# A change to a kernel

A Trainium2 kernel in raw Bass. Each change is traced through the code before it is run; then its result is given, and at the end why.

## The inputs

From the reference program:

~~~python
kernel_name = 'mk_adaln_attn_ffn_d1_seqx_r8_a2a8ef'
~~~

The reference program's inputs, by name, type and shape:

~~~text
x: float32 [64, 32, 512]
itok_B_0_15: int32 [64]
itok_B_2_6: int32 [64]
L0_cond_weights: float32 [16, 32, 32]
L0_attn_qkv_w: float32 [12288, 512]
L0_attn_out_w: float32 [512, 4096]
L0_attn_gate_w: float32 [4096, 512]
L0_attn_norm_w: float32 [4096]
L0_cond2_W_gate: float32 [1376, 512]
L0_cond2_W_up: float32 [1376, 512]
L0_cond2_W_down: float32 [512, 1376]
L0_cond2_A_gate: float32 [1, 16, 16, 512]
L0_cond2_B_gate: float32 [1, 16, 1376, 16]
L0_cond2_A_up: float32 [1, 16, 16, 512]
L0_cond2_B_up: float32 [1, 16, 1376, 16]
L0_cond2_A_down: float32 [1, 16, 16, 1376]
L0_cond2_B_down: float32 [1, 16, 512, 16]
L0_ffn_weight_real: float32 [512, 512]
L0_ffn_bias: float32 [512]
~~~

## The kernel

This version passes the check below. Parts that the changes do not touch are left out, as marked.

~~~python
from contextlib import ExitStack
import numpy as np
import concourse.bass as bass
from concourse import mybir
F32 = mybir.dt.float32
F32R = mybir.dt.float32r
I32 = mybir.dt.int32
U32 = mybir.dt.uint32
ALU = mybir.AluOpType
ACT = mybir.ActivationFunctionType
P = 128
BATCH, SEQ, HID = 64, 32, 512
TOK = BATCH * SEQ
KH = HID // P
NT = 512
NC = TOK // NT
TILES = TOK // P
TPC = NT // P
# ... lines 19 to 25 stand in the diff
HD = HEADS * D
# ... lines 27 to 39 stand in the diff
def ck(c):
# ... lines 41 to 48 stand in the diff
        def sb(name, shape, dt=F32, scope=ctx):
            return scope.enter_context(nc.sbuf_tensor(name, shape, dt))
        banks = [ctx.enter_context(nc.psum_tensor(f"bank{n}", [P, NT], F32)) for n in range(8)]
        bank_q, bank_k, bank_g, bank_v, bank_s, bank_o, bank_x0, bank_x1 = banks
# ... lines 53 to 68 stand in the diff
        aidx = sb("aidx", [P, NG], U32)
        ones = sb("ones", [P, P])
        ident = sb("ident", [P, P])
        bias_sb = sb("bias_sb", [P, KH])
        alpha = sb("alpha", [P, KH])
        att = ExitStack()
# ... lines 75 to 87 left out
        qt = sb("qt", [P, NT], F32, att)
        kt = sb("kt", [P, NT], F32, att)
        vt = sb("vt", [P, TILES, 2 * D], F32, att)
        tg = sb("tg", [P, NT], F32, att)
        sq = sb("sq", [P, NT], F32, att)
        t1 = sb("t1", [P, NT], F32, att)
        go_hi = sb("go_hi", [P, NT], F32R, att)
# ... lines 95 to 124 stand in the diff
        ld_w = [sem(f"ld_w{p}") for p in range(4)]
        ld_v = sem("ld_v")
        ld_m = [sem(f"ld_m{p}") for p in range(2)]
        idx_done, mixw_zero, mixw_done = sem("idx_done"), sem("mixw_zero"), sem("mixw_done")
        mix_done, mix_hi, mix_lo = sem("mix_done"), sem("mix_hi"), sem("mix_lo")
        acc_zero = sem("acc_zero")
        wh_done, wl_done, vh_done, vl_done = sem("wh_done"), sem("wl_done"), sem("vh_done"), sem("vl_done")
        q_done, k_done, g_done, v_done = sem("q_done"), sem("k_done"), sem("g_done"), sem("v_done")
        s_done, o_done, out_done = sem("s_done"), sem("o_done"), sem("out_done")
        q_sil, k_sil, v_sil, g_tanh, sq_done = sem("q_sil"), sem("k_sil"), sem("v_sil"), sem("g_tanh"), sem("sq_done")
        s_masked, t1_done, goh_done, go_done = sem("s_masked"), sem("t1_done"), sem("goh_done"), sem("go_done")
# ... lines 136 to 153 stand in the diff
        def bank_mix(n):
            return banks[n] if n < KH else [bank_o, bank_x0, bank_x1][(n - KH) % 3]
        x_tiles = acc[:, :, :].rearrange("p k (a n) -> p (k a) n", n=HID)
        def three(pe, dst, w_h, w_l, x_h, x_l, first, last):
            pe.matmul(dst, w_h, x_h, start=first, stop=False)
            pe.matmul(dst, w_h, x_l, start=False, stop=False)
            return pe.matmul(dst, w_l, x_h, start=False, stop=last)
        block = ctx.enter_context(nc.Block())
        @block.sync
        def _(sp):
            sp.dma_start(cidx[:, :], cond_idx).then_inc(ld_small, 16)
            sp.dma_start(const[:, :], consts).then_inc(ld_small, 16)
            def load_x(c):
                at = slice(c * TPC, (c + 1) * TPC)
                sp.dma_start(x_tiles[:, at, :], x_tok[:, at, :]).then_inc(ld_x[c], 16)
            load_x(0)
            sp.dma_start(raw_v[:, :, :], v_w[0]).then_inc(ld_v, 16)
            for p in range(4):
                sp.dma_start(raw[:, p, :], head_w[0, p]).then_inc(ld_w[p], 16)
# ... lines 173 to 179 stand in the diff
            def load_head(n):
                for p in range(4):
                    sp.wait_ge(wl_done, 4 * n + p - 3)
                    sp.dma_start(raw[:, p, :], head_w[bass.ds(n, 1), p].rearrange("a p n -> p (a n)")
                                 ).then_inc(ld_w[p], 16)
            load_head(1)
            with sp.Fori(1, HEADS // 2) as m:
                sp.wait_ge(vl_done, 2 * m)
                sp.dma_start(raw_v[:, :, :], v_w[bass.ds(m, 1)].rearrange("a p k n -> p (a k) n")
                             ).then_inc(ld_v, 16)
                load_head(2 * m)
                load_head(2 * m + 1)
            sp.wait_ge(out_acc, 4 * LAST)
# ... lines 193 to 209 stand in the diff
                sp.dma_start(out[o, :, ck(c)], res[:, n % 4, :]).then_inc(stored[n % 4], 16)
            for r in range(4):
                sp.wait_ge(stored[r], 16 * NC * KH // 4)
        @block.gpsimd
        def _(pool):
            pool.wait_ge(idx_done, 1)
            for t in range(TILES):
                pool.indirect_dma_start(gath[:, t, :], None, cond_w,
                                        bass.IndirectOffsetOnAxis(ap=gidx[:, t:t + 1], axis=0)
                                        ).then_inc(ld_gath[t // TPC], 16)
            pool.memset(ones[:, :], 1.0).then_inc(ones_set, 1)
            pool.memset(sq_acc[:, :], 0.0).then_inc(acc_zero, 1)
# ... lines 222 to 226 left out
            pool.wait_ge(mix_done, NC * KH)
            for c in range(NC):
                pool.memset(acc[:, :, ck(c)], 0.0).then_inc(acc_zero, 1)
            with pool.Fori(1, HEADS // 2) as m:
# ... lines 231 to 233 left out
            def gather_a(g):
                if g >= 2:
                    pool.wait_ge(at_done, g - 1)
# ... lines 237 to 247 stand in the diff
                                   ALU.subtract).then_inc(x1_lo, 1)
            pool.wait_ge(ridx_done, 3)
            pool.wait_ge(out_acc, 4 * LAST)
            pool.memset(fstep[:, :], 2 * CONDS * RANK).then_inc(fidx_done, 1)
            gather_a(0)
# ... lines 253 to 260 stand in the diff
                    gather_a(2 * c + 3)
            pool.wait_ge(x1_lo, NC)
# ... lines 263 to 282 stand in the diff
                pe.wait_ge(ld_x[c], 16)
                pe.wait_ge(mixw_done, 4 * (c + 1))
                for k in range(KH):
# ... lines 286 to 288 left out
                    for t in range(TPC):
                        mm = pe.matmul(bank_mix(n)[:, col(t)], x_tiles[:, c * TPC + t, col(k)],
                                       mixw[:, c * TPC + t, :], start=True, stop=True)
                    mm.then_inc(mix_done, 1)
            def project(par, part, c, dst, done):
                for k in range(KH):
                    mm = three(pe, dst[:, :], w_hi[par][:, part, col(k)], w_lo[par][:, part, col(k)],
                               hx_hi[:, k, ck(c)], hx_lo[:, k, ck(c)], k == 0, k == KH - 1)
                mm.then_inc(done, 1)
            def project_v(c, half):
                for t in range(2 * half, 2 * half + 2):
                    at = col(c * TPC + t)
                    for k in range(KH):
                        mm = three(pe, bank_v[:, col(t % 2, 2 * D)], hx_hi[:, k, at], hx_lo[:, k, at],
                                   v_hi[:, k, :], v_lo[:, k, :], k == 0, k == KH - 1)
                mm.then_inc(v_done, 1)
            def attend(u, v, par, c):
                pe.wait_ge(s_masked, u + 1)
                pe.wait_ge(v_sil, 2 * v)
                wait(pe, t1_done, u)
                wait(pe, sq_done, u)
                for t in range(TPC):
                    mm = pe.matmul(bank_o[:, col(t)], vt[:, c * TPC + t, col(par)], sm[:, col(t)],
# ... lines 312 to 321 left out
            def unit(i, j):
                u, c, par, h, m = 8 * i + j, j % 4, j // 4 % 2, 2 * i + j // 4, i + j // 8
                bc, bpar, bh, bm = (j - 1) % 4, (j - 1) // 4 % 2, 2 * i + (j - 1) // 4, i + (j - 1) // 8
# ... lines 325 to 354 left out
                for t in range(TPC):
                    mm = pe.matmul(bank_s[:, col(t)], kt[:, col(t)], qt[:, col(t)], start=True, stop=True)
# ... lines 357 to 365 left out
            pe.wait_ge(mix_lo, NC * KH)
# ... lines 367 to 370 left out
            def sum_squares(c):
                pe.wait_ge(sq_added, LAST + c + 1)
                wait(pe, ms_done, c)
# ... lines 374 to 380 left out
            attend(UNITS - 1, 4 * (HEADS // 2), 1, NC - 1)
            def transpose_a(g):
                pe.wait_ge(ld_ag[g % 2], 16 * (g // 2) + 16)
                wait(pe, at_copied, 2 * g)
                for m in range(2):
                    for k in range(KH):
                        mm = pe.transpose(banks[m][:, col(k)], ag[:, g % 2, col(KH * m + k)], ident[:, :])
# ... lines 388 to 394 stand in the diff
            for g in range(NG):
                if g == 2:
                    for n in range(4):
                        project_out(UNITS - 1, 1, n)
                    sum_squares(NC - 1)
                if g + 1 < NG:
                    transpose_a(g + 1)
                pe.wait_ge(at_copied, 2 * g + 2)
                pe.wait_ge(x1_done, g // GPC + 1)
                if g >= 2:
                    pe.wait_ge(rank_masked, g - 1)
                for m in range(2):
                    for k in range(KH):
# ... lines 408 to 487 stand in the diff
                    n = KH * c + o
                    if n >= 4:
                        pe.wait_ge(res_act, n - 3)
                    for k in range(KH):
                        pe.matmul(banks[4 + n % 4][:, :], sgn[:, k, col(o)], y_hi[:, c % 2, k, :],
                                  start=(k == 0), stop=False)
                        mm = pe.matmul(banks[4 + n % 4][:, :], sgn[:, k, col(o)], y_lo[:, c % 2, k, :],
# ... lines 495 to 501 stand in the diff
        @block.scalar
        def _(act):
            def head_hi(n, p, par):
                act.wait_ge(ld_w[p], 16 * n + 16)
                act.activation(w_hi[par][:, p, :], raw[:, p, :], ACT.Copy).then_inc(wh_done, 1)
            def v_hi_half(m, half):
                if half == 0:
                    act.wait_ge(ld_v, 16 * m + 16)
                at = slice(2 * half, 2 * half + 2)
                act.activation(v_hi[:, at, :], raw_v[:, at, :], ACT.Copy).then_inc(vh_done, 1)
# ... lines 512 to 516 left out
            def silu_v(u_v, c, half):
                act.wait_ge(v_done, 2 * u_v + half + 1)
                act.activation(vt[:, c * TPC + 2 * half:c * TPC + 2 * half + 2, :],
                               bank_v[:, :].rearrange("p (t n) -> p t n", t=2), ACT.Silu).then_inc(v_sil, 1)
            def square(u):
                act.wait_ge(o_done, u + 1)
                wait(act, sq_added, u)
# ... lines 524 to 560 left out
            def x1_his(c):
                act.wait_ge(x1_done, c + 1)
                act.activation(hx_hi[:, :, ck(c)], acc[:, :, ck(c)], ACT.Copy).then_inc(x1_hi, 1)
# ... lines 564 to 588 left out
            copy_at(7)
            def ffn_hi(f, p, par):
# ... lines 591 to 624 stand in the diff
                    act.wait_ge(y_done, n + 1)
                    if c >= 2 and o == 0:
                        act.wait_ge(lin_done, KH * (c - 1))
                    act.activation(y_hi[:, c % 2, o, :], acc[:, o, ck(c)], ACT.Copy).then_inc(yh_done, 1)
            y_his(0)
            for c in range(NC):
# ... lines 631 to 637 stand in the diff
                    if n >= 4:
                        act.wait_ge(stored[n % 4], 16 * (n // 4))
                    act.activation(res[:, n % 4, :], banks[4 + n % 4][:, :], ACT.Identity,
                                   scale=alpha[:, o:o + 1], bias=bias_sb[:, o:o + 1]).then_inc(res_act, 1)
        @block.vector
        def _(dve):
            dve.wait_ge(ld_small, 32)
            dve.tensor_scalar(gidx[:, :], cidx[:, :], float(SEQ), const[:, 0:1], ALU.mult, ALU.add
                              ).then_inc(idx_done, 1)
            dve.memset(mixw[:, :, :], 0.0).then_inc(mixw_zero, 1)
            def head_lo(n, p, par):
                dve.wait_ge(wh_done, 4 * n + p + 1)
                dve.tensor_tensor(w_lo[par][:, p, :], raw[:, p, :], w_hi[par][:, p, :].bitcast(F32),
                                  ALU.subtract).then_inc(wl_done, 1)
            def v_lo_half(m, half):
                dve.wait_ge(vh_done, 2 * m + half + 1)
                at = slice(2 * half, 2 * half + 2)
                dve.tensor_tensor(v_lo[:, at, :], raw_v[:, at, :], v_hi[:, at, :].bitcast(F32),
                                  ALU.subtract).then_inc(vl_done, 1)
            def mixing_weights(c):
                ts = slice(c * TPC, (c + 1) * TPC)
                dve.wait_ge(ld_gath[c], 16 * TPC)
                for b in range(4):
                    rows = slice(SEQ * b, SEQ * (b + 1))
                    dve.tensor_copy(mixw[rows, ts, rows], gath[rows, ts, :]).then_inc(mixw_done, 1)
# ... lines 663 to 696 left out
            def add_out(u, c, n):
                dve.wait_ge(out_done, 4 * u + n + 1)
                dve.tensor_tensor(acc[:, n, ck(c)], acc[:, n, ck(c)], bank_out[n % 2][:, :], ALU.add
                                  ).then_inc(out_acc, 1)
            def unit(i, j, ahead=True, extra=None):
                u, c, par, h, m = 8 * i + j, j % 4, j // 4 % 2, 2 * i + j // 4, i + j // 8
                bc, bpar = (j - 1) % 4, (j - 1) // 4 % 2
# ... lines 704 to 717 left out
                if j > 0:
                    add_out(u - 1, bc, 2)
                    add_out(u - 1, bc, 3)
            unit(0, 0)
            for c in range(1, NC):
                mix_los(c)
# ... lines 724 to 741 stand in the diff
            def mean(c):
                at = sq_acc[:, ck(c)]
                dve.wait_ge(ss_done, c + 1)
                dve.tensor_scalar(at, bank_v[:, :], 4.0 / HD, EPS, ALU.mult, ALU.add).then_inc(ms_done, 1)
                dve.wait_ge(ms_done, c + 1)
                dve.reciprocal(at, at).then_inc(rec_done, 1)
            def norm(c):
                at = acc[:, :, ck(c)]
                dve.wait_ge(rstd_done, c + 1)
                dve.tensor_tensor(at, at, sq_acc[:, ck(c)].unsqueeze(1).to_broadcast([P, KH, NT]),
                                  ALU.mult).then_inc(nrm_done, 1)
                dve.wait_ge(nrm_done, c + 1)
                dve.wait_ge(ld_xt[c], 16)
# ... lines 755 to 763 stand in the diff
                     extra={6: lambda: norm(0), 7: lambda: norm(1)}.get(j))
                if j in (5, 6):
                    mean(j - 5)
            gate_o(UNITS - 1, 1, NC - 1)
            mask_ranks(0)
            mask_ranks(1)
            for n in range(4):
                add_out(UNITS - 1, NC - 1, n)
            mean(2)
            norm(2)
            mask_ranks(2)
# ... lines 775 to 825 stand in the diff
                    dve.wait_ge(bd_done, n + 1)
                    dve.tensor_tensor(acc[:, o, ck(c)], acc[:, o, ck(c)], bank_bd[n % 2][:, :], ALU.add
# ... lines 828 to 842 stand in the diff
                    dve.wait_ge(yh_done, n + 1)
# ... lines 844 to 849 stand in the diff
                    y_los(c + 1)
                for o in range(KH):
                    n = KH * c + o
                    r = res[:, n % 4, :]
                    dve.wait_ge(res_act, n + 1)
                    dve.tensor_tensor(r, r, hx_hi[:, o, ck(c)].bitcast(F32), ALU.add).then_inc(res_a, 1)
                    dve.wait_ge(res_a, n + 1)
                    dve.tensor_tensor(r, r, hx_lo[:, o, ck(c)].bitcast(F32), ALU.add).then_inc(res_done, 1)
# ... lines 858 to 868 left out
def kernel(**inputs):
# ... lines 870 to 873 left out
    lora = np.asarray(inputs["itok_B_2_6"]).astype(np.int32)
    def chunked(w):
        return np.asarray(w).reshape(-1, KH, P).transpose(2, 1, 0)
# ... lines 877 to 880 left out
    head_w = np.stack([by_head[:, 0].reshape(HEADS, P, HID), by_head[:, 1].reshape(HEADS, P, HID),
                       gate.reshape(HEADS, P, HID), outw], 1)
    v_w = by_head[:, 2].reshape(HEADS // 2, 2, P, KH, D).transpose(0, 2, 3, 1, 4).reshape(
        HEADS // 2, P, KH, 2 * D)
    norm = np.asarray(inputs["L0_attn_norm_w"]).reshape(HEADS, D, 1)
    misc = np.concatenate([decay_masks(), norm], 2)
    def padded(w, axis):
        shape = list(w.shape)
        shape[axis] = FC * P - F
# ... lines 890 to 920 stand in the diff
    nc = bacc.Bacc("TRN2", target_bir_lowering=False, num_devices=1)
    args = {n: nc.dram_tensor(n + "_dram", a.shape, mybir.dt.from_np(a.dtype), kind="ExternalInput").ap()
            for n, a in arrays.items()}
    out = nc.dram_tensor("out_dram", (KH, P, TOK), F32, kind="ExternalOutput").ap()
    build(nc, *args.values(), out)
    r = run_bass_kernel_spmd(nc, [{n + "_dram": a for n, a in arrays.items()}], core_ids=[0])
    got = np.asarray(r.results[0]["out_dram"])
    return got.reshape(HID, TOK).T.reshape(BATCH, SEQ, HID)
~~~

## The check

Each version is built for the chip and then run in the instruction-level simulator with its race detector on. The run must end, and the outputs must be finite and agree with the reference within bounds. A version can fail by a data race, a semaphore race, a deadlock, NaN or inf, wrong values, a read of memory that it has not written, or a refusal by the build. The simulator fills memory that was never written with NaN and refuses most reads of bytes that still belong to an earlier tile.

## Change 1, to the kernel above

~~~diff
--- before.py
+++ after.py
@@ -19,7 +19,6 @@
 BPC = NT // SEQ
 HEADS, D = 32, 128
 CONDS, RANK = 16, 16
-RK = CONDS * RANK // P
 F = 1376
 FC = -(-F // P)
 EPS = 1e-5
@@ -27,13 +26,13 @@
 UNITS = HEADS * NC
 FUNITS = FC * NC
 Q, K, G, O = range(4)
-FOUT = KH + RK
 GB = P // RANK
 GT = GB * SEQ
 NG = TOK // GT
 GPC = NT // GT
 LAST = UNITS - NC
-FW_AT = [0, 512, 1024, 1536, 1792]
+FW_AT = [0, HID, 2 * HID, 3 * HID]
+FP = len(FW_AT) - 1
 def wait(eng, sem, value):
     if not isinstance(value, int) or value > 0:
         eng.wait_ge(sem, value)
@@ -41,8 +40,8 @@
     return slice(c * NT, (c + 1) * NT)
 def col(n, w=P):
     return slice(n * w, (n + 1) * w)
-def build(nc, x_tok, x_t, cond_idx, lora_idx, rank_idx, consts, eye, cond_w, head_w, v_w, misc, a_w,
-          ffn_w, b_w, bdown_w, lin_t, bias, out):
+def build(nc, x_tok, x_t, cond_idx, rank_idx, consts, eye, cond_w, head_w, v_w, misc, a_w,
+          ffn_w, b_w, bdown_w, lin_n, lin_t, bias, out):
     with ExitStack() as ctx:
         def sem(name):
             return ctx.enter_context(nc.semaphore(name))
@@ -53,16 +52,13 @@
         bank_out = [bank_x0, bank_x1]
         bank_rank = [bank_s, bank_g]
         bank_f = [bank_s, bank_o, bank_x0, bank_x1]
-        bank_bd = [bank_g, bank_v]
+        bank_bd = [bank_v, bank_q]
         acc = sb("acc", [P, KH, TOK])
         hx_hi = sb("hx_hi", [P, KH, TOK], F32R)
         hx_lo = sb("hx_lo", [P, KH, TOK], F32R)
         sq_acc = sb("sq_acc", [P, TOK])
-        const = sb("const", [P, 4 + GB])
+        const = sb("const", [P, 2 + GB])
         cidx = sb("cidx", [P, TILES], I32)
-        lidx = sb("lidx", [P, BATCH], I32)
-        lidxf = sb("lidxf", [P, BATCH])
-        lmask = sb("lmask", [P, RK, BATCH])
         ridx = sb("ridx", [P, NG], I32)
         fidx = sb("fidx", [P, 2, NG], U32)
         fstep = sb("fstep", [P, NG], U32)
@@ -95,30 +91,43 @@
         go_lo = sb("go_lo", [P, NT], F32R, att)
         gidx = sb("gidx", [P, TILES], U32, att)
         att.close()
-        lt = sb("lt", [P, 4, TOK])
+        norm_stage = ExitStack()
+        lt = sb("lt", [P, NC, TOK], F32, norm_stage)
         x_c = [lt[:, c, :].rearrange("p (k n) -> p k n", k=KH) for c in range(NC)]
-        fb = [lt[:, 2 + par, :].rearrange("p (g n) -> p g n", g=NG) for par in range(2)]
-        td = sb("td", [P, RK, TOK])
-        ag = td[:, 0, :].rearrange("p (b n) -> p b n", b=2)
-        agt = td[:, 1, :].rearrange("p (b n) -> p b n", b=2)
-        bdw = sb("bdw", [P, RK, HID])
-        lin_tt = sb("lin_tt", [P, KH, HID])
+        rk = lt[:, 0:2, :]
+        ag = sb("ag", [P, 2, 2 * HID], F32, norm_stage)
+        agt = sb("agt", [P, 2, 2 * HID], F32, norm_stage)
+        norm_stage.close()
+        rk_lo = sb("rk_lo", [P, 2, TOK], F32R)
+        rk_hi = sb("rk_hi", [P, 2, TOK], F32R)
+        td = sb("td", [P, TOK])
+        bdg = [sb(f"bdg{n}", [P, GPC, HID]) for n in range(2)]
         ffn = ExitStack()
-        fraw = sb("fraw", [P, FW_AT[-1]], F32, ffn)
-        fa_hi = sb("fa_hi", [P, NT], F32R, ffn)
-        fa_lo = sb("fa_lo", [P, NT], F32R, ffn)
-        fw_hi, fw_lo = [], []
-        for par in range(2):
-            fw_hi.append(sb(f"fw_hi{par}", [P, FW_AT[-1]], F32R, ffn))
-            fw_lo.append(sb(f"fw_lo{par}", [P, FW_AT[-1]], F32R, ffn))
+        fw_hi, fw_lo = [None, None], [None, None]
+        for par in (1, 0):
+            fw_hi[par] = sb(f"fw_hi{par}", [P, FW_AT[-1]], F32R, ffn)
+            fw_lo[par] = sb(f"fw_lo{par}", [P, FW_AT[-1]], F32R, ffn)
+            if par == 1:
+                fraw = sb("fraw", [P, FW_AT[-1]], F32, ffn)
+                fa_hi = sb("fa_hi", [P, NT], F32R, ffn)
+                fa_lo = sb("fa_lo", [P, NT], F32R, ffn)
+        lraw = sb("lraw", [P, 2, GPC, 3 * P], F32, ffn)
+        lb_hi = sb("lb_hi", [P, 2, GPC, 2 * P], F32R, ffn)
+        lb_lo = sb("lb_lo", [P, 2, GPC, 2 * P], F32R, ffn)
+        la_hi = sb("la_hi", [P, 2, GPC * P], F32R, ffn)
+        la_lo = sb("la_lo", [P, 2, GPC * P], F32R, ffn)
         sg = sq_acc[:, 0:NT]
         ft = sq_acc[:, NT:2 * NT]
         ffn.close()
-        y_hi = sb("y_hi", [P, 2, KH, NT], F32R)
-        y_lo = sb("y_lo", [P, 2, KH, NT], F32R)
+        lin_stage = ExitStack()
+        lin_tt = sb("lin_tt", [P, KH, HID], F32, lin_stage)
+        lin_stage.close()
         sgn = sb("sgn", [P, KH, HID], F32R)
-        res = lt[:, 0, :].rearrange("p (r n) -> p r n", r=4)
-        absw = [fraw[:, col(k, HID)] for k in range(KH - 1)] + [sq_acc[:, 2 * NT:2 * NT + HID]]
+        bdg.append(sb("bdg2", [P, GPC, HID]))
+        res = sb("res", [P, 4, NT])
+        y_lo = rk_lo[:, :, :].rearrange("p a (o n) -> p a o n", o=KH)
+        y_hi = rk_hi[:, :, :].rearrange("p a (o n) -> p a o n", o=KH)
+        lin_rows = [fraw[:, col(k, HID)] for k in range(KH - 1)] + [sq_acc[:, 2 * NT:2 * NT + HID]]
         ld_small, ones_set, ld_late = sem("ld_small"), sem("ones_set"), sem("ld_late")
         ld_gath = [sem(f"ld_gath{c}") for c in range(NC)]
         ld_x = [sem(f"ld_x{c}") for c in range(NC)]
@@ -136,18 +145,20 @@
         sq_added, out_acc = sem("sq_added"), sem("out_acc")
         ld_xt = [sem(f"ld_xt{c}") for c in range(NC)]
         ld_ag = [sem(f"ld_ag{n}") for n in range(2)]
-        lidxf_done, lmask_done, ridx_done = sem("lidxf_done"), sem("lmask_done"), sem("ridx_done")
+        ridx_done, rk_hi_done, rk_lo_done = sem("ridx_done"), sem("rk_hi_done"), sem("rk_lo_done")
         fidx_done, fidx_seen, at_done, at_copied = sem("fidx_done"), sem("fidx_seen"), sem("at_done"), sem("at_copied")
         ss_done, ms_done, rec_done, rstd_done = sem("ss_done"), sem("ms_done"), sem("rec_done"), sem("rstd_done")
         nrm_done, x1_done, x1_hi, x1_lo = sem("nrm_done"), sem("x1_done"), sem("x1_hi"), sem("x1_lo")
         rank_done, rank_masked, facc_zero = sem("rank_done"), sem("rank_masked"), sem("facc_zero")
-        ld_f = [sem(f"ld_f{p}") for p in range(4)]
-        ld_fb = [sem(f"ld_fb{p}") for p in range(2)]
+        ld_f = [sem(f"ld_f{p}") for p in range(FP)]
+        ld_lw = [sem(f"ld_lw{p}") for p in range(2)]
+        lbh_done, lbl_done, lah_done, lal_done = sem("lbh_done"), sem("lbl_done"), sem("lah_done"), sem("lal_done")
+        la_done, td_done, td_acc = sem("la_done"), sem("td_done"), sem("td_acc")
         fh_done, fl_done = sem("fh_done"), sem("fl_done")
         fg_done, fu_done, fo_done = sem("fg_done"), sem("fu_done"), sem("fo_done")
         fg_sil, fact_done, fah_done, fal_done, f_acc = sem("fg_sil"), sem("fact_done"), sem("fah_done"), sem("fal_done"), sem("f_acc")
-        ld_bd, ld_lt = sem("ld_bd"), sem("ld_lt")
-        sgn_done, abs_done, asum_done, alpha_done = sem("sgn_done"), sem("abs_done"), sem("asum_done"), sem("alpha_done")
+        ld_bd = [sem(f"ld_bd{n}") for n in range(3)]
+        ld_ln, ld_lt, sgn_done, alpha_done = sem("ld_ln"), sem("ld_lt"), sem("sgn_done"), sem("alpha_done")
         td_masked, bd_done, y_done, yh_done, yl_done = sem("td_masked"), sem("bd_done"), sem("y_done"), sem("yh_done"), sem("yl_done")
         lin_done, res_act, res_a, res_done = sem("lin_done"), sem("res_act"), sem("res_a"), sem("res_done")
         stored = [sem(f"stored{r}") for r in range(4)]
@@ -173,7 +184,6 @@
             load_x(1)
             load_x(2)
             load_x(3)
-            sp.dma_start(lidx[:, :], lora_idx).then_inc(ld_late, 16)
             sp.dma_start(ridx[:, :], rank_idx).then_inc(ld_late, 16)
             sp.dma_start(bias_sb[:, :], bias).then_inc(ld_late, 16)
             sp.dma_start(ident[:, :], eye).then_inc(ld_late, 16)
@@ -193,17 +203,20 @@
             for c in range(NC):
                 sp.dma_start(lt[:, c, :], x_t[:, c, :]).then_inc(ld_xt[c], 16)
             sp.wait_ge(out_acc, 4 * UNITS)
-            for p in range(4):
+            for p in range(FP):
                 sp.dma_start(fraw[:, FW_AT[p]:FW_AT[p + 1]], ffn_w[0, :, FW_AT[p]:FW_AT[p + 1]]
                              ).then_inc(ld_f[p], 16)
-            sp.dma_start(bdw[:, :, :], bdown_w).then_inc(ld_bd, 16)
-            sp.dma_start(lin_tt[:, :, :], lin_t).then_inc(ld_lt, 16)
             with sp.Fori(1, FC) as f:
-                for p in range(4):
-                    sp.wait_ge(fl_done, 4 * f + p - 3)
+                for p in range(FP):
+                    sp.wait_ge(fl_done, FP * f + p - FP + 1)
                     sp.dma_start(fraw[:, FW_AT[p]:FW_AT[p + 1]],
                                  ffn_w[bass.ds(f, 1), :, FW_AT[p]:FW_AT[p + 1]].rearrange("a p n -> p (a n)")
                                  ).then_inc(ld_f[p], 16)
+            sp.wait_ge(fl_done, FP * FC)
+            for o in range(KH):
+                sp.dma_start(lin_rows[o], lin_n[o]).then_inc(ld_ln, 16)
+            sp.wait_ge(fo_done, KH * (FUNITS - NC))
+            sp.dma_start(lin_tt[:, :, :], lin_t).then_inc(ld_lt, 16)
             for n in range(NC * KH):
                 c, o = n // KH, n % KH
                 sp.wait_ge(res_done, n + 1)
@@ -237,11 +250,18 @@
                 pool.indirect_dma_start(ag[:, g % 2, :], None, a_w,
                                         bass.IndirectOffsetOnAxis(ap=aidx[:, g:g + 1], axis=0)
                                         ).then_inc(ld_ag[g % 2], 16)
-            def gather_fb(par):
-                for g in range(NG):
-                    pool.indirect_dma_start(fb[par][:, g, :], None, b_w,
-                                            bass.IndirectOffsetOnAxis(ap=fidx[:, par, g:g + 1], axis=0)
-                                            ).then_inc(ld_fb[par], 16)
+            def gather_lora(slot, par, c):
+                for g in range(GPC):
+                    n = GPC * c + g
+                    pool.indirect_dma_start(lraw[:, slot, g, :], None, b_w,
+                                            bass.IndirectOffsetOnAxis(ap=fidx[:, par, n:n + 1], axis=0)
+                                            ).then_inc(ld_lw[slot], 16)
+            def gather_bdown(c):
+                for g in range(GPC):
+                    n = GPC * c + g
+                    pool.indirect_dma_start(bdg[c % 3][:, g, :], None, bdown_w,
+                                            bass.IndirectOffsetOnAxis(ap=aidx[:, n:n + 1], axis=0)
+                                            ).then_inc(ld_bd[c % 3], 16)
             def split_x1(c):
                 pool.wait_ge(x1_hi, c + 1)
                 pool.tensor_tensor(hx_lo[:, :, ck(c)], acc[:, :, ck(c)], hx_hi[:, :, ck(c)].bitcast(F32),
@@ -253,8 +273,9 @@
             gather_a(1)
             for c in range(NC):
                 if c == NC - 1:
-                    pool.wait_ge(x1_done, NC - 1)
-                    gather_fb(0)
+                    pool.wait_ge(out_acc, 4 * UNITS)
+                    gather_lora(0, 0, 0)
+                    gather_lora(1, 0, 1)
                 split_x1(c)
                 if c < NC - 1:
                     gather_a(2 * c + 2)
@@ -263,20 +284,31 @@
             for c in range(NC):
                 pool.wait_ge(rank_done, GPC * (c + 1))
                 pool.memset(acc[:, :, ck(c)], 0.0).then_inc(facc_zero, 1)
-            pool.memset(td[:, :, :], 0.0).then_inc(facc_zero, 1)
-            gather_fb(1)
-            def next_fb(m, par):
-                pool.wait_ge(fu_done, 8 * m - 4 + 4 * par)
-                pool.tensor_tensor(fidx[:, par, :], fidx[:, par, :], fstep[:, :], ALU.add
-                                   ).then_inc(fidx_done, 1)
-                pool.wait_ge(fidx_done, 2 * m + par)
+            pool.memset(td[:, :], 0.0).then_inc(facc_zero, 1)
+            gather_bdown(0)
+            gather_bdown(1)
+            def next_lora(m, j):
+                u, c, par, f = 8 * m + j, j % 4, j // 4 % 2, 2 * m + j // 4
+                pool.wait_ge(lbl_done, u - 1)
+                pool.wait_ge(la_done, u - 1)
+                if c == 0 and not (isinstance(f, int) and f < 2):
+                    pool.tensor_tensor(fidx[:, par, :], fidx[:, par, :], fstep[:, :], ALU.add
+                                       ).then_inc(fidx_done, 1)
+                    pool.wait_ge(fidx_done, f)
                 pool.sem_inc(fidx_seen, 1)
-                gather_fb(par)
+                gather_lora(j % 2, par, c)
             pool.wait_ge(fidx_done, 1)
-            with pool.Fori(1, FC // 2) as m:
-                next_fb(m, 0)
-                next_fb(m, 1)
-            next_fb(FC // 2, 0)
+            for j in range(2, 8):
+                next_lora(0, j)
+            with pool.Fori(1, FUNITS // 8) as m:
+                for j in range(8):
+                    next_lora(m, j)
+            for j in range(FUNITS % 8):
+                next_lora(FUNITS // 8, j)
+            pool.wait_ge(fo_done, KH * (FUNITS - NC))
+            gather_bdown(2)
+            pool.wait_ge(bd_done, KH)
+            gather_bdown(3)
         @block.tensor
         def _(pe):
             def mix(c):
@@ -388,7 +420,7 @@
                 mm.then_inc(at_done, 1)
             pe.wait_ge(q_sil, UNITS)
             pe.wait_ge(k_sil, UNITS)
-            pe.wait_ge(ld_late, 64)
+            pe.wait_ge(ld_late, 48)
             transpose_a(0)
             pe.wait_ge(s_masked, UNITS)
             pe.wait_ge(g_tanh, UNITS)
@@ -408,80 +440,97 @@
                         mm = pe.matmul(bank_rank[g % 2][:, col(m, GT)], agt[:, g % 2, col(KH * m + k)],
                                        acc[:, k, col(g, GT)], start=(k == 0), stop=(k == KH - 1))
                 mm.then_inc(rank_done, 1)
-            def up_or_gate(par, part, c, dst, done):
+            def transpose_la(u, slot, chunk_loads):
+                pe.wait_ge(ld_lw[slot], 16 * GPC * chunk_loads)
+                wait(pe, lal_done, u)
+                for g in range(GPC):
+                    mm = pe.transpose(bank_v[:, col(g)], lraw[:, slot, g, col(2)], ident[:, :])
+                mm.then_inc(la_done, 1)
+            def up_or_gate(u, j, part, c, dst, done):
+                par, slot = j // 4 % 2, j % 2
                 for k in range(KH):
                     at = slice(FW_AT[part] + k * P, FW_AT[part] + (k + 1) * P)
                     three(pe, dst[:, :], fw_hi[par][:, at], fw_lo[par][:, at],
                           hx_hi[:, k, ck(c)], hx_lo[:, k, ck(c)], k == 0, False)
+                if part == 0:
+                    pe.wait_ge(lbl_done, u + 1)
                 for g in range(GPC):
-                    mm = pe.matmul(dst[:, col(g, GT)], fb[par][:, GPC * c + g, col(part)],
-                                   lt[:, part, col(GPC * c + g, GT)], start=False, stop=(g == GPC - 1))
+                    at = col(GPC * c + g, GT)
+                    mm = three(pe, dst[:, col(g, GT)], lb_hi[:, slot, g, col(part)],
+                               lb_lo[:, slot, g, col(part)], rk_hi[:, part, at], rk_lo[:, part, at],
+                               False, g == GPC - 1)
                 mm.then_inc(done, 1)
+            def down_ranks(u, j):
+                pe.wait_ge(fal_done, u + 1)
+                pe.wait_ge(lal_done, u + 1)
+                wait(pe, td_acc, u)
+                for g in range(GPC):
+                    mm = three(pe, bank_g[:, col(g, GT)], la_hi[:, j % 2, col(g)], la_lo[:, j % 2, col(g)],
+                               fa_hi[:, col(g, GT)], fa_lo[:, col(g, GT)], True, True)
+                mm.then_inc(td_done, 1)
             def funit(i, j, front=True):
                 u, c, par, f = 8 * i + j, j % 4, j // 4 % 2, 2 * i + j // 4
                 bpar, bf = (j - 1) // 4 % 2, 2 * i + (j - 1) // 4
                 def downs(ns):
                     for n in ns:
-                        g = FOUT * (u - 1) + n
-                        if n == 0:
-                            pe.wait_ge(fal_done, u)
-                            if (j - 1) % 4 == 0:
-                                pe.wait_ge(fl_done, 4 * bf + 4)
+                        g = KH * (u - 1) + n
+                        if n == 0 and (j - 1) % 4 == 0:
+                            pe.wait_ge(fl_done, FP * bf + FP)
                         if not isinstance(g, int) or g > 3:
                             pe.wait_ge(f_acc, g - 3)
                         at = slice(FW_AT[2] + n * P, FW_AT[2] + (n + 1) * P)
-                        three(pe, bank_f[(FOUT * (j - 1) + n) % 4][:, :], fw_hi[bpar][:, at],
-                              fw_lo[bpar][:, at], fa_hi[:, :], fa_lo[:, :], True, True
-                              ).then_inc(fo_done, 1)
+                        three(pe, bank_f[n][:, :], fw_hi[bpar][:, at], fw_lo[bpar][:, at],
+                              fa_hi[:, :], fa_lo[:, :], True, True).then_inc(fo_done, 1)
                 if front:
                     if isinstance(i, int) and i == 0:
                         pe.wait_ge(x1_lo, c + 1)
+                    if isinstance(i, int) and i == 0 and j < NC:
+                        pe.wait_ge(rk_lo_done, c + 1)
                     if c == 0:
-                        pe.wait_ge(fl_done, 4 * f + 1)
-                        pe.wait_ge(ld_fb[par], 16 * NG * (i + j // 8) + 16 * NG)
+                        pe.wait_ge(fl_done, FP * f + 1)
                     wait(pe, fg_sil, u)
-                    up_or_gate(par, 0, c, bank_q, fg_done)
+                    up_or_gate(u, j, 0, c, bank_q, fg_done)
                 if j > 0:
+                    down_ranks(u - 1, j - 1)
                     downs(range(3))
                 if front:
+                    if not (isinstance(i, int) and u == FUNITS - 1):
+                        transpose_la(u + 1, (j + 1) % 2, 4 * i + (j + 1) // 2 + 1)
                     if c == 0:
-                        pe.wait_ge(fl_done, 4 * f + 2)
+                        pe.wait_ge(fl_done, FP * f + 2)
                     wait(pe, fact_done, u)
-                    up_or_gate(par, 1, c, bank_k, fu_done)
+                    up_or_gate(u, j, 1, c, bank_k, fu_done)
                 if j > 0:
-                    downs(range(3, FOUT))
+                    downs(range(3, KH))
+            pe.wait_ge(ms_done, NC)
+            transpose_la(0, 0, 1)
+            funit(0, 0)
             pe.wait_ge(rank_masked, NG)
-            funit(0, 0)
             funit(0, 1)
             pe.wait_ge(x1_lo, NC)
+            pe.wait_ge(rk_lo_done, NC)
             with pe.Fori(0, FC // 2 - 1) as i:
                 for j in range(2, 10):
                     funit(i, j)
             def bdown(c):
                 pe.wait_ge(td_masked, c + 1)
+                pe.wait_ge(ld_bd[c % 3], 16 * GPC * (c // 3 + 1))
                 for o in range(KH):
                     n = KH * c + o
                     if n >= 2:
                         pe.wait_ge(y_done, n - 1)
-                    for r in range(RK):
-                        mm = pe.matmul(bank_bd[n % 2][:, :], bdw[:, r, col(o)], td[:, r, ck(c)],
-                                       start=(r == 0), stop=(r == RK - 1))
+                    for g in range(GPC):
+                        mm = pe.matmul(bank_bd[n % 2][:, col(g, GT)], bdg[c % 3][:, g, col(o)],
+                                       td[:, col(GPC * c + g, GT)], start=True, stop=True)
                     mm.then_inc(bd_done, 1)
-            def sum_weights():
-                pe.wait_ge(abs_done, KH)
-                for o in range(KH):
-                    for k in range(KH):
-                        mm = pe.matmul(bank_bd[0][:, o:o + 1], absw[k][:, col(o)], ones[:, 0:1],
-                                       start=(k == 0), stop=(k == KH - 1))
-                mm.then_inc(asum_done, 1)
-            for j in range(2, 13):
-                funit(FC // 2 - 1, j, front=j < 12)
-                if j == 9:
-                    sum_weights()
-                    pe.wait_ge(alpha_done, 1)
-                    pe.wait_ge(ld_bd, 16)
-                if j >= 10:
-                    bdown(j - 10)
+            for j in range(2, 12):
+                funit(FC // 2 - 1, j)
+            pe.wait_ge(lal_done, FUNITS)
+            pe.wait_ge(fg_sil, FUNITS)
+            bdown(0)
+            funit(FC // 2 - 1, 12, front=False)
+            bdown(1)
+            bdown(2)
             def linear(c):
                 pe.wait_ge(yl_done, KH * (c + 1))
                 for o in range(KH):
@@ -495,7 +544,7 @@
                                        start=False, stop=(k == KH - 1))
                     mm.then_inc(lin_done, 1)
             bdown(NC - 1)
-            pe.wait_ge(f_acc, FOUT * FUNITS)
+            pe.wait_ge(f_acc, KH * FUNITS)
             pe.wait_ge(sgn_done, KH)
             for c in range(NC):
                 linear(c)
@@ -591,34 +640,51 @@
                 act.wait_ge(ld_f[p], 16 * f + 16)
                 at = slice(FW_AT[p], FW_AT[p + 1])
                 act.activation(fw_hi[par][:, at], fraw[:, at], ACT.Copy).then_inc(fh_done, 1)
+            def ranks_hi(c):
+                act.wait_ge(rank_masked, GPC * (c + 1))
+                act.activation(rk_hi[:, :, ck(c)], rk[:, :, ck(c)], ACT.Copy).then_inc(rk_hi_done, 1)
+            def lora_hi(u, slot, slot_loads):
+                act.wait_ge(ld_lw[slot], 16 * GPC * slot_loads)
+                act.activation(lb_hi[:, slot, :, :], lraw[:, slot, :, 0:2 * P], ACT.Copy).then_inc(lbh_done, 1)
+                act.wait_ge(la_done, u + 1)
+                act.activation(la_hi[:, slot, :], bank_v[:, 0:GPC * P], ACT.Copy).then_inc(lah_done, 1)
             def funit(i, j, ahead=True):
                 u, c, par, f = 8 * i + j, j % 4, j // 4 % 2, 2 * i + j // 4
                 act.wait_ge(fg_done, u + 1)
                 wait(act, fact_done, u)
                 act.activation(sg, bank_q[:, :], ACT.Silu).then_inc(fg_sil, 1)
-                if ahead:
+                if ahead and c < FP:
                     ffn_hi(f + 1, c, 1 - par)
+                if isinstance(u, int) and u + 1 < NC - 1:
+                    ranks_hi(c + 1)
+                if not (isinstance(i, int) and u == FUNITS - 1):
+                    lora_hi(u + 1, (j + 1) % 2, 4 * i + (j + 1) // 2 + 1)
                 act.wait_ge(fact_done, u + 1)
                 act.activation(fa_hi[:, :], ft, ACT.Copy).then_inc(fah_done, 1)
-            for p in range(4):
-                ffn_hi(0, p, 0)
+            act.wait_ge(x1_done, NC)
+            ranks_hi(0)
+            ffn_hi(0, 0, 0)
+            lora_hi(0, 0, 1)
+            ffn_hi(0, 1, 0)
+            ffn_hi(0, 2, 0)
             funit(0, 0)
             funit(0, 1)
+            ranks_hi(3)
             with act.Fori(0, FC // 2 - 1) as i:
                 for j in range(2, 10):
                     funit(i, j)
             for j in range(2, 12):
                 funit(FC // 2 - 1, j, ahead=j < 8)
-                if j == 8:
-                    act.wait_ge(fl_done, 4 * FC)
+                if j == 9:
+                    act.wait_ge(ld_ln, 16 * KH)
+                    for o in range(KH):
+                        act.activation(lin_rows[o], lin_rows[o], ACT.Abs, scale=1.0 / HID,
+                                       accum_out=alpha[:, o:o + 1]).then_inc(alpha_done, 1)
+                if j == 11:
                     act.wait_ge(ld_lt, 16)
                     for k in range(KH):
-                        act.activation(absw[k], lin_tt[:, k, :], ACT.Abs).then_inc(abs_done, 1)
-                if j == 9:
-                    act.wait_ge(fo_done, FOUT * (FUNITS - NC))
-                    for k in range(KH):
                         act.activation(sgn[:, k, :], lin_tt[:, k, :], ACT.Sign).then_inc(sgn_done, 1)
-            act.wait_ge(fo_done, FOUT * FUNITS)
+            act.wait_ge(fo_done, KH * FUNITS)
             def y_his(c):
                 for o in range(KH):
                     n = KH * c + o
@@ -631,7 +697,7 @@
                 if c + 1 < NC:
                     y_his(c + 1)
                 if c == 0:
-                    act.wait_ge(alpha_done, 1)
+                    act.wait_ge(alpha_done, KH)
                 for o in range(KH):
                     n = KH * c + o
                     act.wait_ge(lin_done, n + 1)
@@ -724,18 +790,13 @@
             dve.wait_ge(acc_zero, 2)
             unit(0, 1)
             dve.wait_ge(acc_zero, 1 + NC)
-            dve.wait_ge(ld_late, 64)
-            dve.tensor_scalar(aidx[:, :], ridx[:, :], float(RANK), const[:, 3:4], ALU.mult, ALU.add
+            dve.wait_ge(ld_late, 48)
+            dve.tensor_scalar(aidx[:, :], ridx[:, :], float(RANK), const[:, 1:2], ALU.mult, ALU.add
                               ).then_inc(ridx_done, 1)
             dve.wait_ge(ridx_done, 1)
             for par in range(2):
                 dve.tensor_scalar(fidx[:, par, :], aidx[:, :], float(par * CONDS * RANK), None, ALU.add
                                   ).then_inc(ridx_done, 1)
-            dve.tensor_copy(lidxf[:, :], lidx[:, :]).then_inc(lidxf_done, 1)
-            dve.wait_ge(lidxf_done, 1)
-            for r in range(RK):
-                dve.tensor_scalar(lmask[:, r, :], lidxf[:, :], const[:, 1 + r:2 + r], 0.5,
-                                  ALU.is_equal, ALU.mult).then_inc(lmask_done, 1)
             with dve.Fori(0, HEADS // 2 - 1) as i:
                 for j in range(2, 10):
                     unit(i, j)
@@ -755,9 +816,9 @@
                 dve.tensor_tensor(at, at, x_c[c], ALU.add).then_inc(x1_done, 1)
             def mask_ranks(g):
                 dve.wait_ge(rank_done, g + 1)
-                dve.tensor_tensor(lt[:, 0:2, col(g, GT)].rearrange("p m (b s) -> p m b s", s=SEQ),
+                dve.tensor_tensor(rk[:, :, col(g, GT)].rearrange("p m (b s) -> p m b s", s=SEQ),
                                   bank_rank[g % 2][:, :].rearrange("p (m b s) -> p m b s", m=2, s=SEQ),
-                                  const[:, 4:4 + GB].unsqueeze(1).unsqueeze(3).to_broadcast([P, 2, GB, SEQ]),
+                                  const[:, 2:2 + GB].unsqueeze(1).unsqueeze(3).to_broadcast([P, 2, GB, SEQ]),
                                   ALU.mult).then_inc(rank_masked, 1)
             for j in range(2, 8):
                 unit(HEADS // 2 - 1, j, ahead=j < 4,
@@ -775,51 +836,72 @@
             mean(3)
             mask_ranks(3)
             norm(3)
-            for g in range(4, NG):
-                mask_ranks(g)
+            mask_ranks(4)
+            mask_ranks(5)
+            def ranks_lo(c):
+                dve.wait_ge(rk_hi_done, c + 1)
+                dve.tensor_tensor(rk_lo[:, :, ck(c)], rk[:, :, ck(c)], rk_hi[:, :, ck(c)].bitcast(F32),
+                                  ALU.subtract).then_inc(rk_lo_done, 1)
+            def lora_lo(u, slot):
+                dve.wait_ge(lbh_done, u + 1)
+                dve.tensor_tensor(lb_lo[:, slot, :, :], lraw[:, slot, :, 0:2 * P],
+                                  lb_hi[:, slot, :, :].bitcast(F32), ALU.subtract).then_inc(lbl_done, 1)
+                dve.wait_ge(lah_done, u + 1)
+                dve.tensor_tensor(la_lo[:, slot, :], bank_v[:, 0:GPC * P],
+                                  la_hi[:, slot, :].bitcast(F32), ALU.subtract).then_inc(lal_done, 1)
             def ffn_lo(f, p, par):
-                dve.wait_ge(fh_done, 4 * f + p + 1)
+                dve.wait_ge(fh_done, FP * f + p + 1)
                 at = slice(FW_AT[p], FW_AT[p + 1])
                 dve.tensor_tensor(fw_lo[par][:, at], fraw[:, at], fw_hi[par][:, at].bitcast(F32),
                                   ALU.subtract).then_inc(fl_done, 1)
-            def add_down(u, j, n):
-                c = j % 4
-                dve.wait_ge(fo_done, FOUT * u + n + 1)
-                dst = acc[:, n, ck(c)] if n < KH else td[:, n - KH, ck(c)]
-                dve.tensor_tensor(dst, dst, bank_f[(FOUT * j + n) % 4][:, :], ALU.add).then_inc(f_acc, 1)
+            def add_down(u, c, n):
+                dve.wait_ge(fo_done, KH * u + n + 1)
+                dve.tensor_tensor(acc[:, n, ck(c)], acc[:, n, ck(c)], bank_f[n][:, :], ALU.add
+                                  ).then_inc(f_acc, 1)
             def funit(i, j, front=True, ahead=True):
                 u, c, par, f = 8 * i + j, j % 4, j // 4 % 2, 2 * i + j // 4
+                bc = (j - 1) % 4
                 if j > 0:
+                    dve.wait_ge(td_done, u)
+                    dve.tensor_tensor(td[:, ck(bc)], td[:, ck(bc)], bank_g[:, :], ALU.add
+                                      ).then_inc(td_acc, 1)
                     for n in range(3):
-                        add_down(u - 1, j - 1, n)
-                if ahead:
+                        add_down(u - 1, bc, n)
+                if ahead and c < FP:
                     ffn_lo(f + 1, c, 1 - par)
-                if j > 0:
-                    for n in range(3, FOUT):
-                        add_down(u - 1, j - 1, n)
+                if isinstance(u, int) and u + 1 < NC - 1:
+                    ranks_lo(c + 1)
                 if front:
+                    if not (isinstance(i, int) and u == FUNITS - 1):
+                        lora_lo(u + 1, (j + 1) % 2)
                     dve.wait_ge(fu_done, u + 1)
                     dve.wait_ge(fg_sil, u + 1)
                     dve.tensor_tensor(ft, sg, bank_k[:, :], ALU.mult).then_inc(fact_done, 1)
+                if j > 0:
+                    add_down(u - 1, bc, 3)
+                if front:
                     dve.wait_ge(fah_done, u + 1)
                     dve.tensor_tensor(fa_lo[:, :], ft, fa_hi[:, :].bitcast(F32), ALU.subtract
                                       ).then_inc(fal_done, 1)
-            for p in range(4):
-                ffn_lo(0, p, 0)
+            ranks_lo(0)
+            ffn_lo(0, 0, 0)
+            lora_lo(0, 0)
+            mask_ranks(6)
+            mask_ranks(7)
+            ffn_lo(0, 1, 0)
+            ffn_lo(0, 2, 0)
             funit(0, 0)
             dve.wait_ge(facc_zero, 1 + NC)
             funit(0, 1)
+            ranks_lo(3)
             with dve.Fori(0, FC // 2 - 1) as i:
                 for j in range(2, 10):
                     funit(i, j)
-            dve.wait_ge(lmask_done, RK)
             def mask_td(c):
-                dve.wait_ge(f_acc, FOUT * (FUNITS - NC + c + 1))
-                for r in range(RK):
-                    at = td[:, r, ck(c)].rearrange("p (b s) -> p b s", s=SEQ)
-                    half = lmask[:, r, c * BPC:(c + 1) * BPC].unsqueeze(2).to_broadcast([P, BPC, SEQ])
-                    m = dve.tensor_tensor(at, at, half, ALU.mult)
-                m.then_inc(td_masked, 1)
+                dve.wait_ge(td_acc, FUNITS - NC + c + 1)
+                at = td[:, ck(c)].rearrange("p (g b s) -> p g b s", g=GPC, s=SEQ)
+                half = const[:, 2:2 + GB].unsqueeze(1).unsqueeze(3).to_broadcast([P, GPC, GB, SEQ])
+                dve.tensor_tensor(at, at, half, ALU.mult).then_inc(td_masked, 1)
             def add_bdown(c):
                 for o in range(KH):
                     n = KH * c + o
@@ -828,15 +910,11 @@
                                       ).then_inc(y_done, 1)
             for j in range(2, 13):
                 funit(FC // 2 - 1, j, front=j < 12, ahead=j < 8)
-                if j == 9:
-                    dve.wait_ge(asum_done, 1)
-                    dve.tensor_scalar(alpha[:, :], bank_bd[0][:, 0:KH], 1.0 / HID, None, ALU.mult
-                                      ).then_inc(alpha_done, 1)
-                if 10 <= j < 12:
-                    add_bdown(j - 10)
                 if j >= 9:
                     mask_td(j - 9)
-            add_bdown(2)
+                if j == 11:
+                    add_bdown(0)
+            add_bdown(1)
             def y_los(c):
                 for o in range(KH):
                     n = KH * c + o
@@ -844,6 +922,7 @@
                     dve.tensor_tensor(y_lo[:, c % 2, o, :], acc[:, o, ck(c)],
                                       y_hi[:, c % 2, o, :].bitcast(F32), ALU.subtract).then_inc(yl_done, 1)
             y_los(0)
+            add_bdown(2)
             add_bdown(3)
             for c in range(NC):
                 if c + 1 < NC:
@@ -890,31 +969,31 @@
         return np.concatenate([w, np.zeros(shape, w.dtype)], axis)
     def hidden(w):
         return padded(np.asarray(w), 0).reshape(FC, P, KH, P).transpose(0, 3, 2, 1).reshape(FC, P, HID)
-    downw = padded(np.asarray(inputs["L0_cond2_W_down"]), 1).reshape(HID, FC, P).transpose(1, 2, 0)
-    adown = padded(np.asarray(inputs["L0_cond2_A_down"])[0], 2).reshape(CONDS * RANK, FC, P).transpose(1, 2, 0)
+    down_w = padded(np.asarray(inputs["L0_cond2_W_down"]), 1).reshape(HID, FC, P).transpose(1, 2, 0)
     ffn_w = np.concatenate([hidden(inputs["L0_cond2_W_gate"]), hidden(inputs["L0_cond2_W_up"]),
-                            downw, adown], 2)
+                            down_w], 2)
     def ranks(w):
         w = padded(np.asarray(w)[0], 1).transpose(0, 2, 1).reshape(CONDS * RANK, FC, P)
         return w.transpose(1, 0, 2).reshape(FC * CONDS * RANK, P)
-    b_w = np.concatenate([ranks(inputs["L0_cond2_B_gate"]), ranks(inputs["L0_cond2_B_up"])], 1)
+    adown = padded(np.asarray(inputs["L0_cond2_A_down"])[0], 2).reshape(CONDS * RANK, FC, P)
+    b_w = np.concatenate([ranks(inputs["L0_cond2_B_gate"]), ranks(inputs["L0_cond2_B_up"]),
+                          adown.transpose(1, 0, 2).reshape(FC * CONDS * RANK, P)], 1)
     a_w = np.concatenate([np.asarray(inputs[n])[0].reshape(CONDS * RANK, HID)
                           for n in ("L0_cond2_A_gate", "L0_cond2_A_up")], 1)
-    bdown = np.asarray(inputs["L0_cond2_B_down"])[0].transpose(0, 2, 1).reshape(RK, P, HID).transpose(1, 0, 2)
+    bdown = np.asarray(inputs["L0_cond2_B_down"])[0].transpose(0, 2, 1).reshape(CONDS * RANK, HID)
     lin = np.asarray(inputs["L0_ffn_weight_real"])
     rows = np.arange(P)
-    consts = np.stack([rows % SEQ, rows // RANK, rows // RANK + P // RANK, rows % RANK]
+    consts = np.stack([rows % SEQ, rows % RANK]
                       + [0.5 * (rows // RANK == j) for j in range(GB)], 1).astype(np.float32)
     arrays = dict(
         x_tok=x.reshape(TILES, P, HID).transpose(1, 0, 2),
         x_t=x.reshape(NC, NT, KH, P).transpose(3, 0, 2, 1).reshape(P, NC, KH * NT),
         cond_idx=np.repeat(cond.reshape(TILES, 4).T, SEQ, 0),
-        lora_idx=np.repeat(lora.reshape(1, BATCH), P, 0),
         rank_idx=np.repeat(lora.reshape(NG, GB).T, RANK, 0),
         consts=consts, eye=np.eye(P, dtype=np.float32),
         cond_w=np.asarray(inputs["L0_cond_weights"]).reshape(CONDS * SEQ, SEQ),
         head_w=head_w, v_w=v_w, misc=misc, a_w=a_w, ffn_w=ffn_w, b_w=b_w, bdown_w=bdown,
-        lin_t=chunked(lin),
+        lin_n=lin.reshape(KH, P, HID), lin_t=chunked(lin),
         bias=np.asarray(inputs["L0_ffn_bias"]).reshape(KH, P).T,
     )
     arrays = {n: np.ascontiguousarray(a) for n, a in arrays.items()}
~~~

### Trace

**Step 1. Hunks in order.**
- Constants: `RK` and `FOUT` go. `FW_AT` becomes 0, 512, 1024, 1536, so `FP` = 3.
- `build` arguments: `lora_idx` goes, `lin_n` comes.
- `bank_bd` = [bank_v, bank_q]. `const` is 10 wide. `lidx`, `lidxf`, `lmask` go.
- SBUF layout: `lt`, `ag`, `agt` in `norm_stage`; `rk_lo`, `rk_hi`, `td`, `bdg`; the `ffn` stack with `lraw`, `lb_*`, `la_*`; then `lin_tt`, `sgn`, `bdg2`, `res`; `y_*` are views of `rk_*`.
- Semaphores: `rk_*`, `ld_lw`, `lb*`, `la*`, `td_done`, `td_acc`, `ld_bd[3]`, `ld_ln`.
- SP: `ld_late` total 48, three weight parts, `lin_rows`, late `lin_tt`.
- Pool: `gather_lora`, `gather_bdown`, `next_lora`.
- PE: `transpose_la` in bank_v, `down_ranks` in bank_g, `bank_f[n]`, new `bdown`.
- ACT: `ranks_hi`, `lora_hi`, Abs with `accum_out`.
- DVE: `ranks_lo`, `lora_lo`, `td` add; `add_down` of n=3 moved behind `fact_done`.
- Host: `adown` moves into `b_w`, `bdown_w` becomes [256, 512], `consts` loses two columns.

**Step 2. Does it fit?** Base: acc, hx_hi, hx_lo 32 KiB each and sq_acc 8 give 106496 bytes. The stage takes rk_lo 16, rk_hi 16, td 8, bdg 8, fw 4×6, fraw 6, fa 4, lraw 6, lb 8, la 4 = 100 KiB = 102400. Small tensors are ones 512, ident 512, const 40, cidx 64, ridx 32, fidx 64, fstep 32, aidx 32, bias and alpha 32 = 1320. The sum is 210216 against about 212992 usable (208 KiB, the Trainium skill's SBUF page). It fits.

**Step 3. Are the aliases sound?** With offsets in the stage, `rk` = lt rows 0..1 and `rk_lo` share bytes 0..16K. `ranks_lo(c)` is an in-place elementwise subtract on identical columns. `rk_hi` covers lt rows 2..3, that is x_c[2] and x_c[3]; `act.wait_ge(x1_done, NC)` closes it. `td` covers `ag` and `bdg0/1` cover `agt`; Pool has waited for `rank_done` 8, after every transpose and rank matmul. `lin_tt` and `sgn` at 48..56K cover fw_hi1 and part of fw_lo1, `bdg2` at 56..60K the rest. `fo_done` ≥ 4·40 = 160 means unit 39, the last of parity 1, is finished. `res` at 60..68K covers fraw and fa_hi, and is written only after `lin_done`.

**Step 4. Gathers.** Row index is ridx·16 + rows%16, now const column 1; `consts` has it there. `adown` as [FC·256, 128] uses the same fidx, +256 for par 1, +512 per step. `next_lora`: u=2 waits for `lbl_done` 1 and `la_done` 1, so unit 0 has released slot 0. At m=1, j=0: f=2, the update raises `fidx_done` to 2 and the wait is 2. Last, m=5: f=10, wait 10. The old fidx readers are units ≤ u-5, finished because their loads were consumed. Loads per slot for unit v: 32·(v//2+1); `4 * i + (j + 1) // 2 + 1` gives that for v = u+1, for instance u=1: v=2, 2 loads. These counts agree.

**Step 5. Can lb_hi or la_hi be overwritten early?** ACT in unit u writes slot (j+1)%2, last used by u-1. For `lb_hi`, ACT has passed `fg_done` u+1; gate(u) follows up(u-1) on PE, and matmuls complete in program order. For `la_hi`, ACT waits for `la_done` u+2, issued by PE after `down_ranks(u - 1)`. Both are ordered. bank_v reuse is held by `wait(pe, lal_done, u)`, and bank_g by `td_acc`.

**Step 6. Startup deadlock?** PE rank g=6 and 7 need `rank_masked` 5 and 6; DVE runs `mask_ranks(4)` and `(5)` before `ranks_lo(0)`. Then PE runs `transpose_la(0)`, ACT `la_hi`, DVE `lora_lo(0)`, then masks 6 and 7, and PE can pass `rank_masked` 8 before funit(0,1). Pool's `out_acc` 512 needs only `add_out` of the last unit, ahead of `mean(2)`. No cycle appears.

**Step 7. Steady-state banks.** `downs` at g = 4(u-1)+n waits for `f_acc` g-3, which is the add of the same bank_f[n] from unit u-2. For u=2, n=0: g=4, wait 1. Correct.

**Step 8. What protects fa_hi and fa_lo?** The readers are `downs(range(3))`, `down_ranks` and `downs(range(3, KH))`. PE order in funit(u): gate(u), down_ranks(u-1), downs 0..2 of u-1, transpose, up(u) with `fu_done`, then down 3 of u-1, reading `fa_hi[:, :], fa_lo[:, :]`.
DVE order is now `dve.wait_ge(fu_done, u + 1)`, the multiply with `fact_done`, and only then `add_down(u - 1, bc, 3)`, which waits for `fo_done` 4u. `fa_lo` is written after that add, so it is safe.
ACT does `act.wait_ge(fact_done, u + 1)` and then `act.activation(fa_hi[:, :], ft, ACT.Copy)`. Does fact_done imply that down 3 of u-1 has finished? In the removed order, `for n in range(3, FOUT)` adds stood before the multiply, so it did. Now it does not.

**Step 9. Test at u=1.** PE: up(1) raises `fu_done` to 2, then down 3 of unit 0 reads `fa_hi`, later raising `fo_done` to 4. DVE: `fu_done` 2 and `fg_sil` 2, multiply, `fact_done` 2. ACT: `fact_done` 2 met, writes `fa_hi` for unit 1. The other ACT waits in the unit are `fg_done` 2, `ld_lw`, `la_done` 3 and the weight loads. `la_done` 3 comes from transpose_la(2), which is ahead of up(1) and therefore ahead of down 3. None carries `fo_done` 4. PE's read and ACT's write of the same 2 KiB are unordered, and this repeats for every later unit up to 43. Engines synchronise only through semaphores, so this is a real race.

**Step 10. Tail, briefly.** `bdown(0)` waits for `lal_done` 44 (bank_v) and `fg_sil` 44 (bank_q). `gather_bdown(3)` waits for `bd_done` 4, and its load count of 64 matches. The Abs rows with scale 1/512 sum to the mean per output row. `sgn` over `lin_tt` is in place. `y_hi` over `rk_hi` waits for `fo_done` 176. No further fault was found.

**Step 11. Forecast.** Layout, counts and startup hold. The finding is the moved `add_down(u - 1, bc, 3)`: `fact_done` no longer covers the last down projection, so ACT's write of `fa_hi` races PE's read from unit 1 on. No wait closes it on any schedule, and the race detector should report it before values are compared.

Verdict before the run: it fails with a data race (chance of passing: 5 in 100).

### Result

The version failed with a data race.

~~~text
RaceCondition: Single-core race (core 0)
WRITE(fa_hi) without proper synchronization with prior op READ(fa_hi) which is PE instruction #10532, but this WRITE is only synchronized with PE instructions through #10529.
Prior Instruction I-2691 :  PE Matmult out=[dt.float32@bank7_set:[[512, 128], [1, 512]]] in=[dt.float32r@fa_hi_set:[[512, 128], [1, 512]], dt.float32r@fw_lo0_set+1408:[[1536, 128], [1, 128]]] start_tensor_calc=False stop_tensor_calc=True tile_size=(128, 128) tile_position=(0, 0)  update:S[fo_done]++1
Current Instruction I-4724 : ACT Activation wait:S[fact_done]>=2 out=[dt.float32r@fa_hi_set:[[512, 128], [1, 512]]] in=[dt.float32@sq_acc_set+512:[[2048, 128], [1, 512]], 0, 1, 0] func=ActivationFunctionType.Copy  update:S[fah_done]++1
~~~

## Trying a fix

Steps 8 and 9 found this: ACT I-4724, waiting only for fact_done>=2, writes fa_hi, while PE I-2691 (#10532, on bank7) reads it for the last down projection of unit 0; ACT is covered through #10529. ACT needs fo_done at KH * u.

~~~diff
--- before.py
+++ after.py
@@ -661,4 +661,5 @@
                     lora_hi(u + 1, (j + 1) % 2, 4 * i + (j + 1) // 2 + 1)
                 act.wait_ge(fact_done, u + 1)
+                wait(act, fo_done, KH * u)
                 act.activation(fa_hi[:, :], ft, ACT.Copy).then_inc(fah_done, 1)
             act.wait_ge(x1_done, NC)
~~~

fo_done at 4u follows the last read of fa_hi by unit u-1, and down_ranks stands earlier on PE. No cycle appears: that down projection waits only for f_acc 4(u-1), which DVE raises one unit earlier. At u = 0 the helper emits nothing. fa_lo is already held by add_down of n = 3. The remaining risk is a second fault in the new aliases, the tail or the left-out lines, which the early stop hid. Chance of passing: 81 in 100.

The patched version passed the check.

The pass confirms the cause: with `wait(act, fo_done, KH * u)` ahead of the copy, no other fault shows, in the simulator only, since the patched version was not run on a chip. This cures the fault and keeps the late `add_down(u - 1, bc, 3)`. It gives up the overlap of ACT's `fa_hi` write with down projection 3. Issuing all four downs before up on PE is another place to mend: `fu_done`, and through it `fact_done`, would then cover the last read of `fa_hi`.

## Why change 1 failed

The deciding rule is the Trainium skill's, in its architecture overview: engines run in parallel and are ordered only through semaphores, and unsynchronised access to the same memory is a real hazard. Before the change, the adds of `for n in range(3, FOUT)` stood before the multiply, so `fact_done` also implied the late downs. A chip has no order here either, so down projection 3 of one unit could read some or all of the next unit's `fa_hi`. No chip run shows whether the timing would hit that window.

The trace in hindsight. The forecast was right, and by the real cause; steps 8 and 9 decided it. Step 9's list of ACT's other waits in unit 1 is incomplete: it leaves out `fact_done` 1 and the `rank_masked` 6 of `ranks_hi(2)`, neither of which carries `fo_done` 4. Recounted: 106496 + 102400 + 1320 = 210216 bytes; `fo_done` 160 ends unit 39; `fidx_done` ends at 10; the second `ld_bd[0]` load ends at 64. Step 2 leaves out the attention stage, whose tensors are partly unprinted; the build went through. The patched version settles, for the simulator only, the doubts about aliases, start-up and tail in steps 3 to 7 and 10.

To carry over. When an instruction is moved, together with its wait, behind a semaphore increment, list every buffer whose reuse relied on that increment to carry the wait: here `fact_done` had also vouched that PE was done reading `fa_hi`, not only that the new product was ready.
